# A change to a kernel

A Trainium2 kernel in Tile for eight cores. Each change is traced through the code before it is run; then its result is given, and at the end why.

## The reference

~~~python
import numpy as np
import jax
import jax.numpy as jnp
def _softmax(x, axis=-1):
    return jax.nn.softmax(x, axis=axis)
def _gelu(x):
    return jax.nn.gelu(x, approximate=True)
def _silu(x):
    return jax.nn.silu(x)
def _sigmoid(x):
    return jax.nn.sigmoid(x)
def _layernorm(x, axis=-1, eps=1e-05):
    m = jnp.mean(x, axis=axis, keepdims=True)
    v = jnp.var(x, axis=axis, keepdims=True)
    return (x - m) / jnp.sqrt(v + eps)
def _scatter_add(tgt, idx, src, axis=0):
    return tgt.at[idx].add(src)
def _segment_sum(src, seg, n):
    return jax.ops.segment_sum(src, seg, n)
kernel_name = 'mk_adaln_d1_jaxref_r8_c58ec4'
def setup_float32(seed: int=0):
    np.random.seed(seed)
    _w = jnp.asarray
    def _L0_attn_setup():
        import jax, jax.numpy as jnp
        import numpy as np
        N_HEADS = 16
        HIDDEN = 128
        HEAD_DIM = 64
        BSZ = 4
        SEQ = 128
        SCALE = HEAD_DIM ** (-0.5)
        key = jax.random.key(0)
        k_x, k_q, k_k, k_v, k_o = jax.random.split(key, 5)
        s = HIDDEN ** (-0.5)
        return {'x': jax.random.normal(k_x, (BSZ, SEQ, HIDDEN), dtype=jnp.float32), 'wq': jax.random.normal(k_q, (N_HEADS * HEAD_DIM, HIDDEN), dtype=jnp.float32) * s, 'wk': jax.random.normal(k_k, (N_HEADS * HEAD_DIM, HIDDEN), dtype=jnp.float32) * s, 'wv': jax.random.normal(k_v, (N_HEADS * HEAD_DIM, HIDDEN), dtype=jnp.float32) * s, 'wo': jax.random.normal(k_o, (HIDDEN, N_HEADS * HEAD_DIM), dtype=jnp.float32) * s}
    _L0_attn_in = _L0_attn_setup()
    def _L0_ffn_setup():
        import jax, jax.numpy as jnp
        import numpy as np
        B, T, C = (2, 128, 128)
        H = 512
        E_R, E_S, K = (8, 2, 2)
        def _rmsnorm(x, g):
            eps = jnp.finfo(x.dtype).eps
            return x * jax.lax.rsqrt(jnp.mean(x * x, axis=-1, keepdims=True) + eps) * g
        def _experts_mlp(x, g, W1, b1, W2, b2):
            xn = _rmsnorm(x, g)
            h = jnp.einsum('btc,ech->bteh', xn, W1) + b1
            h = jax.nn.gelu(h, approximate=False)
            return jnp.einsum('bteh,ehc->btec', h, W2) + b2
        key = jax.random.key(0)
        ks = jax.random.split(key, 12)
        s = 0.02
        return {'u': jax.random.normal(ks[0], (B, T, C), dtype=jnp.float32), 'g_shared': jnp.ones((C,), jnp.float32), 'W1_s': jax.random.normal(ks[1], (E_S, C, H), jnp.float32) * s, 'b1_s': jax.random.normal(ks[2], (E_S, H), jnp.float32) * s, 'W2_s': jax.random.normal(ks[3], (E_S, H, C), jnp.float32) * s, 'b2_s': jax.random.normal(ks[4], (E_S, C), jnp.float32) * s, 'g_routed': jnp.ones((C,), jnp.float32), 'W1_r': jax.random.normal(ks[5], (E_R, C, H), jnp.float32) * s, 'b1_r': jax.random.normal(ks[6], (E_R, H), jnp.float32) * s, 'W2_r': jax.random.normal(ks[7], (E_R, H, C), jnp.float32) * s, 'b2_r': jax.random.normal(ks[8], (E_R, C), jnp.float32) * s, 'centroids': jax.random.normal(ks[9], (C, E_R), jnp.float32) * s}
    _L0_ffn_in = _L0_ffn_setup()
    _L0_c = _w((lambda *s: np.random.randn(*s).astype(np.float32) * 0.05)(8, 128))
    _L0_wmod = _w((lambda *s: np.random.randn(*s).astype(np.float32) * 0.05)(128, 6 * 128) * 128 ** (-0.5))
    _d = {'L0_attn_x': _L0_attn_in['x'], 'L0_attn_wq': _L0_attn_in['wq'], 'L0_attn_wk': _L0_attn_in['wk'], 'L0_attn_wv': _L0_attn_in['wv'], 'L0_attn_wo': _L0_attn_in['wo'], 'L0_ffn_g_shared': _L0_ffn_in['g_shared'], 'L0_ffn_W1_s': _L0_ffn_in['W1_s'], 'L0_ffn_b1_s': _L0_ffn_in['b1_s'], 'L0_ffn_W2_s': _L0_ffn_in['W2_s'], 'L0_ffn_b2_s': _L0_ffn_in['b2_s'], 'L0_ffn_g_routed': _L0_ffn_in['g_routed'], 'L0_ffn_W1_r': _L0_ffn_in['W1_r'], 'L0_ffn_b1_r': _L0_ffn_in['b1_r'], 'L0_ffn_W2_r': _L0_ffn_in['W2_r'], 'L0_ffn_b2_r': _L0_ffn_in['b2_r'], 'L0_ffn_centroids': _L0_ffn_in['centroids'], 'L0_c': _L0_c, 'L0_wmod': _L0_wmod}
    _x0 = _d['L0_attn_x']
    _d['L0_attn_x'] = jax.random.normal(jax.random.fold_in(jax.random.key(0), 1), (8, 512, 128), dtype=_x0.dtype)
    del _x0
    return _d
def reference_float32(L0_attn_x, L0_attn_wq, L0_attn_wk, L0_attn_wv, L0_attn_wo, L0_ffn_g_shared, L0_ffn_W1_s, L0_ffn_b1_s, L0_ffn_W2_s, L0_ffn_b2_s, L0_ffn_g_routed, L0_ffn_W1_r, L0_ffn_b1_r, L0_ffn_W2_r, L0_ffn_b2_r, L0_ffn_centroids, L0_c, L0_wmod):
    def _L0_attn_ref(x, wq, wk, wv, wo):
        import jax, jax.numpy as jnp
        import numpy as np
        N_HEADS = 16
        HIDDEN = 128
        HEAD_DIM = 64
        BSZ = 4
        SEQ = 128
        SCALE = HEAD_DIM ** (-0.5)
        bsz, seqlen, _ = x.shape
        xq = jnp.einsum('bsh,oh->bso', x, wq)
        xk = jnp.einsum('bsh,oh->bso', x, wk)
        xv = jnp.einsum('bsh,oh->bso', x, wv)
        xq = xq.reshape(bsz, N_HEADS, seqlen, HEAD_DIM)
        xk = xk.reshape(bsz, N_HEADS, seqlen, HEAD_DIM)
        xv = xv.reshape(bsz, N_HEADS, seqlen, HEAD_DIM)
        scores = jnp.einsum('bhid,bhjd->bhij', xq, xk) * SCALE
        scores = jax.nn.softmax(scores, axis=-1)
        out = jnp.einsum('bhij,bhjd->bhid', scores, xv)
        out = out.reshape(bsz, seqlen, N_HEADS * HEAD_DIM)
        return jnp.einsum('bso,ho->bsh', out, wo)
    def _L0_ffn_ref(u, g_shared, W1_s, b1_s, W2_s, b2_s, g_routed, W1_r, b1_r, W2_r, b2_r, centroids):
        import jax, jax.numpy as jnp
        import numpy as np
        B, T, C = (2, 128, 128)
        H = 512
        E_R, E_S, K = (8, 2, 2)
        def _rmsnorm(x, g):
            eps = jnp.finfo(x.dtype).eps
            return x * jax.lax.rsqrt(jnp.mean(x * x, axis=-1, keepdims=True) + eps) * g
        def _experts_mlp(x, g, W1, b1, W2, b2):
            xn = _rmsnorm(x, g)
            h = jnp.einsum('btc,ech->bteh', xn, W1) + b1
            h = jax.nn.gelu(h, approximate=False)
            return jnp.einsum('bteh,ehc->btec', h, W2) + b2
        h_s = _experts_mlp(u, g_shared, W1_s, b1_s, W2_s, b2_s).sum(axis=-2)
        scores = jax.nn.sigmoid(u @ centroids)
        gpk, i_topk = jax.lax.top_k(scores, K)
        gk = gpk / scores.sum(axis=-1, keepdims=True)
        routed_all = _experts_mlp(u, g_routed, W1_r, b1_r, W2_r, b2_r)
        routed_topk = jnp.take_along_axis(routed_all, i_topk[..., None], axis=2)
        h_r = (gk[..., None] * routed_topk).sum(axis=-2)
        return u + h_s + h_r
    x = L0_attn_x
    mod = (_silu(L0_c) @ L0_wmod).reshape(L0_c.shape[0], 6, 1, -1)
    sa, ca, ga, sb, cb, gb = (mod[:, 0], mod[:, 1], mod[:, 2], mod[:, 3], mod[:, 4], mod[:, 5])
    ga = (2 * (ga >= 0) - 1) * jnp.maximum(jnp.abs(ga), 0.25)
    gb = (2 * (gb >= 0) - 1) * jnp.maximum(jnp.abs(gb), 0.25)
    h = _layernorm(x, axis=-1) * (1 + ca) + sa
    x = x + ga * _L0_attn_ref(h, L0_attn_wq, L0_attn_wk, L0_attn_wv, L0_attn_wo)
    h = _layernorm(x, axis=-1) * (1 + cb) + sb
    x = x + gb * _L0_ffn_ref(h, L0_ffn_g_shared, L0_ffn_W1_s, L0_ffn_b1_s, L0_ffn_W2_s, L0_ffn_b2_s, L0_ffn_g_routed, L0_ffn_W1_r, L0_ffn_b1_r, L0_ffn_W2_r, L0_ffn_b2_r, L0_ffn_centroids)
    return x
_drawn_inputs = setup_float32
def setup_float32(seed=0):
    import zlib
    import numpy as np
    out = dict(_drawn_inputs(seed))
    spreads = {'L0_ffn_g_shared': (1.0, 0.6), 'L0_ffn_g_routed': (1.0, 0.6)}
    factors = {'L0_ffn_W1_s': 2.922,
     'L0_ffn_b1_s': 8.0,
     'L0_ffn_W2_s': 2.837,
     'L0_ffn_b2_s': 8.0,
     'L0_ffn_W1_r': 8.0,
     'L0_ffn_b1_r': 8.0,
     'L0_ffn_W2_r': 8.0,
     'L0_ffn_b2_r': 44.843,
     'L0_ffn_centroids': 8.0}
    for name, (base, spread) in spreads.items():
        noise = np.random.default_rng([zlib.crc32(name.encode()), seed]).standard_normal(out[name].shape)
        drawn = base * np.exp(spread * noise) if base else spread * noise
        out[name] = jnp.asarray(drawn.astype(out[name].dtype))
    for name, factor in factors.items():
        out[name] = (out[name] * factor).astype(out[name].dtype)
    return out
def setup_inputs():
    return {k: jnp.asarray(v).astype(jnp.bfloat16) for k, v in setup_float32(0).items()}
def reference(**inputs):
    out = reference_float32(**{k: v.astype(jnp.float32) for k, v in inputs.items()})
    return jax.tree.map(lambda v: v.astype(jnp.bfloat16), out)
~~~

## The kernel

This version passes the check below. Parts that the changes do not touch are left out, as marked.

~~~python
from contextlib import ExitStack
from concourse import mybir, bass
import concourse.tile as tile
from concourse.masks import make_identity
from concourse.replica_groups import CoreAddress, get_dma_mask_from_physical, logical_to_physical_core_id
AF = mybir.ActivationFunctionType
ALU = mybir.AluOpType
BF = mybir.dt.bfloat16
F32 = mybir.dt.float32
ET = mybir.EngineType
SHIFT = -40.0
PSUM = bass.MemoryType.PSUM
def input_shard_spec():
    b = ("core_a", "core_b", "hbm")
    return {"L0_attn_x": (b, None, None), "L0_c": (b, None)}
def bc(ap, shape):
    return ap.broadcast_to(shape)
def kernel(tc, ins, outs):
    nc = tc.nc
    out = outs[0]
    V, A, G, T = nc.vector, nc.scalar, nc.gpsimd, nc.tensor
    with ExitStack() as es:
        cp = es.enter_context(tc.tile_pool(name="const", bufs=1))
        wp = es.enter_context(tc.tile_pool(name="work", bufs=2))
        es.enter_context(tc.manual_schedule(engines={ET.PE, ET.Activation, ET.DVE, ET.Pool}))
        xin = ins["L0_attn_x"]
        X0 = cp.tile([128, 128], BF, name="X0")
        X1 = cp.tile([128, 3, 128], BF, name="X1")
        col = cp.tile([128, 3], BF, name="col")
        W3 = [cp.tile([128, 8, 128], BF, name=f"W{i}") for i in range(3)]
        wmA = cp.tile([128, 256], BF, name="wmA")
        wmB = cp.tile([128, 512], BF, name="wmB")
        wo = cp.tile([128, 1024], BF, name="wo")
        b1t = cp.tile([10, 512], BF, name="b1t")
        b2 = cp.tile([10, 128], BF, name="b2")
        cen = cp.tile([128, 8], BF, name="cen")
        W1 = cp.tile([128, 10, 512], BF, name="W1")
        W2 = cp.tile([128, 10, 4, 128], BF, name="W2")
        def xg(g):
            return X0[:] if g == 0 else X1[:, g - 1, :]
        def qkv(i, k):
            return dict(out=W3[i][:], in_=ins[k].rearrange("(b p) c -> p b c" if i == 2 else "(p b) c -> p b c", b=8))
        nc.sync.dma_start(out=X0[:], in_=xin[0].rearrange("(h q p) c -> q h p c", h=2, q=4)[0])
        nc.scalar.dma_start(out=col[:, 0:1], in_=ins["L0_c"].rearrange("a c -> c a"))
        G.dma_start(out=wmA[:], in_=ins["L0_wmod"][:, 0:256])
# ... lines 46 to 48 left out
        for hf in range(2):
            nc.sync.dma_start(out=X1[64 * hf:64 * hf + 64], in_=xin[0, 256 * hf + 64:256 * hf + 256, :].rearrange("(g p) c -> p g c", p=64))
        nc.sync.dma_start(out=wmB[:], in_=ins["L0_wmod"][:, 256:768])
        nc.sync.dma_start(out=wo[:], in_=ins["L0_attn_wo"][:, :])
        nc.sync.dma_start(out=col[:, 1:2], in_=ins["L0_ffn_g_shared"][:].rearrange("(c a) -> c a", a=1))
        nc.sync.dma_start(out=col[:, 2:3], in_=ins["L0_ffn_g_routed"][:].rearrange("(c a) -> c a", a=1))
        nc.sync.dma_start(out=cen[:], in_=ins["L0_ffn_centroids"][:, :])
        nc.sync.dma_start(out=b1t[0:2, :], in_=ins["L0_ffn_b1_s"][:, :])
        nc.sync.dma_start(out=b1t[2:10, :], in_=ins["L0_ffn_b1_r"][:, :])
        nc.sync.dma_start(out=W1[:, 0:2], in_=ins["L0_ffn_W1_s"].rearrange("e c h -> c e h"))
        nc.sync.dma_start(out=W1[:, 2:10], in_=ins["L0_ffn_W1_r"].rearrange("e c h -> c e h"))
        nc.sync.dma_start(out=W2[:, 0:2], in_=ins["L0_ffn_W2_s"].rearrange("e (p k) c -> p e k c", k=4))
        nc.sync.dma_start(out=W2[:, 2:10], in_=ins["L0_ffn_W2_r"].rearrange("e (p k) c -> p e k c", k=4))
        nc.sync.dma_start(out=b2[0:8, :], in_=ins["L0_ffn_b2_r"][:, :])
        nc.sync.dma_start(out=b2[8:10, :], in_=ins["L0_ffn_b2_s"][:, :])
        b1k = cp.tile([128, 3, 128], BF, name="b1k")
        G.memset(b1k[:], 0.0)
        nc.sync.dma_start(out=b1k[0:4, 0, :], in_=ins["L0_ffn_b1_s"][0].rearrange("(p k) -> k p", k=4))
        for e in range(2):
            nc.sync.dma_start(out=b1k[0:4, e + 1, :], in_=ins["L0_ffn_b1_r"][e].rearrange("(p k) -> k p", k=4))
        A.preload_act_table_set("natural_log_exp_and_others")
        warm = cp.tile([128, 512], BF, name="warm")
        V.memset(warm[:], 0.0)
        idf = cp.tile([128, 128], F32, name="idf")
        make_identity(nc, idf[:])
        idb = cp.tile([128, 128], BF, name="idb")
        G.tensor_copy(idb[:], idf[:])
        mhalf = cp.tile([128, 3, 1], F32, name="mhalf")
        G.memset(mhalf[:], -0.5)
        ebase = cp.tile([128, 8], F32, name="ebase")
        G.memset(ebase[:], 2.718281828459045)
        hT, QT, KT, VA, OT = [], [], [], [], []
        for g in range(4):
            hT.append(cp.tile([128, 128], BF, name=f"hT{g}"))
            QT.append(cp.tile([128, 2, 16, 32], BF, name=f"QT{g}"))
            KT.append(cp.tile([128, 2, 16, 32], BF, name=f"KT{g}"))
            VA.append(cp.tile([128, 2, 2, 4, 65], BF, name=f"VA{g}"))
            OT.append(cp.tile([128, 8, 128], BF, name=f"OT{g}"))
            G.memset(VA[g][:, :, :, :, 64:65], 1.0)
        WT = [cp.tile([128, 1024], BF, name=f"WT{i}") for i in range(3)]
        WoT = cp.tile([128, 8, 128], BF, name="WoT")
        mrow = cp.tile([128, 4, 128], F32, name="mrow")
        gbb = cp.tile([128, 128], BF, name="gbb")
        saca = cp.tile([128, 2], F32, name="saca")
        b1T = cp.tile([128, 4, 10], F32, name="b1T")
        cenf = cp.tile([128, 8], F32, name="cenf")
        Rall = cp.tile([128, 8, 2, 4, 1], F32, name="Rall")
        xT = cp.tile([128, 512], BF, name="xT")
        lg = cp.tile([128, 4, 8], F32, name="lg")
        pw = cp.tile([128, 4, 8], F32, name="pw")
        nl = cp.tile([128, 4, 8], F32, name="nl")
        bounce = nc.dram_tensor("bounce", [512, 128], F32)
        base4 = cp.tile([128, 4, 128], F32, name="base4")
        bs4 = cp.tile([128, 4, 128], F32, name="bs4")
        psI = tc.tile_pool(name="psI", bufs=1, space=PSUM)
        pi_ = psI.__enter__()
        bk = [pi_.tile([128, 512], F32, name=f"bk{i}") for i in range(8)]
        def mt(shape, dt, name):
            return pm_.tile(shape, dt, tag="m", name=name)
        def small(name, n=1):
            return wp.tile([128, n], F32, tag=name, name=name)
        def rstd_pool(var, eps, tag):
            e, r = small(tag + "e"), small(tag + "r")
            G.tensor_scalar(e[:], var, eps, None, op0=ALU.add)
            G.tensor_tensor(r[:], e[:], mhalf[:, 0], op=ALU.pow)
            return r
        def rstd_act(var, eps, tag):
            e, r = small(tag + "e"), small(tag + "r")
            A.activation(e[:], var, AF.Ln, bias=eps)
            A.activation(r[:], e[:], AF.Exp, scale=-0.5)
            return r
        def stats(x, mv):
            st = small("bs6", 6)
            V.bn_stats(st[:], x)
            V.bn_aggr(mv, st[:])
        def ln1_t(g, xn):
            pt = mt([128, 128], BF, "pt")
            T.transpose(pt[:], xn[:], idb[:])
            return pt
        def ln1_b(g, pt):
            V.tensor_scalar(hT[g][:], pt[:], saca[:, 1:2], saca[:, 0:1], op0=ALU.mult, op1=ALU.add)
        def wtr(i, pa, pb):
            for b in range(8):
                T.transpose((pa if b < 5 else pb)[:, 128 * (b % 5):128 * (b % 5) + 128], W3[i][:, b, :], idb[:])
        def wev(i, pa, pb):
            for cp_, p, lo, n in ((V.tensor_copy, pa, 0, 5), (A.copy, pb, 5, 3)):
                cp_(WT[i][:].rearrange("h (c b q) -> h b c q", b=8, c=16)[:, lo:lo + n], p[:, 0:128 * n].rearrange("h (b c q) -> h b c q", b=n, c=16))
        def qkm(g, i, half, pq):
            for c in range(8):
                pos = 4 * (c % 2) + c // 2
                for hf in range(2):
                    T.matmul(pq[64 * hf:64 * hf + 64, 64 * pos:64 * pos + 64], lhsT=WT[i][:, 64 * (8 * half + c):64 * (8 * half + c) + 64],
                             rhs=hT[g][:, 64 * hf:64 * hf + 64], start=True, stop=True)
        def qkc(g, i, half, pq, copy, pp=slice(0, 2), lo=0, hi=8):
            copy((QT, KT)[i][g][:, pp, 8 * half + lo:8 * half + hi, :], pq[:].rearrange("p (c q t) -> p q c t", c=8, q=2)[:, pp, lo:hi, :])
        def qk(g, i, half, copy):
            pq = mt([128, 512], F32, "pq")
            qkm(g, i, half, pq)
            qkc(g, i, half, pq, copy)
        def vproj(g, hf, copy):
            wv = WT[2][:].rearrange("p (i j r) -> p i j r", i=2, j=4)
            pv = mt([128, 512], F32, "pv")
            for pp in range(2):
                for j in range(4):
                    T.matmul(pv[32 * j:32 * j + 32, 256 * pp:256 * pp + 256], lhsT=hT[g][:, 64 * hf + 32 * pp:64 * hf + 32 * pp + 32],
                             rhs=wv[:, :, j, :], start=True, stop=True, tile_position=(0, 32 * j))
            copy(VA[g][:, hf, :, :, 0:64], pv[:].rearrange("p (a b d) -> p a b d", a=2, b=4))
        VS = {}
        def vfull(g, hf, copy):
            if hf == 0:
                VS[g] = wp.tile([128, 16, 65], BF, tag="VS", name="VS")
# ... lines 160 to 164 left out
            if hf == 2:
                vb = nc.dram_tensor(f"vb{g}", [128, 1040], BF)
# ... lines 167 to 171 left out
        def S_(n):
            q, jb = n // 4, n % 4
            g, pp = q // 2, q % 2
            S = St[n] = ps_.tile([128, 2, 512], F32, tag="s", name="S")
            for hd in range(2):
                T.matmul(S[:, hd, :], lhsT=KT[g][64 * hd:64 * hd + 64, pp, 4 * jb:4 * jb + 4, :],
                         rhs=QT[g][64 * hd:64 * hd + 64, pp, :, :], start=True, stop=True)
        def E_(n):
            P = Pt[n] = wp.tile([128, 2, 512], BF, tag="P", name="P", bufs=6)
            A.activation(P[:], St.pop(n)[:], AF.Exp, scale=0.125, bias=SHIFT)
        def AV_(n):
            q, jb = n // 4, n % 4
            g, pp = q // 2, q % 2
            if jb == 0:
                Ot[q] = po_.tile([128, 2, 512], F32, tag="o", name="O")
            P = Pt.pop(n)
            O = Ot[q][:, :, 0:260].rearrange("p h (b d) -> p h b d", b=4)
            if n > 26 and jb < 3:
                T.matmul(Ot[q][:, 0, 260:512], lhsT=idb[:], rhs=warm[:, 0:252], start=(jb == 0), stop=False, skip_group_check=True)
            for hd in range(2):
                for ib in range(4):
                    T.matmul(O[:, hd, ib, :], lhsT=P[:, hd, 128 * ib:128 * ib + 128], rhs=VA[g][:, hd, pp, jb, :],
                             start=(jb == 0 and ib == 0 and not (n > 26 and hd == 0)), stop=(jb == 3 and ib == 3), skip_group_check=True)
            if jb == 3:
                norm(q)
        Ons = {}
        def norm(q):
            O = Ot.pop(q)[:, :, 0:260].rearrange("p h (b d) -> p h b d", b=4)
            V.reciprocal(Rall[:, q], O[:, :, :, 64:65])
            On = Ons[q] = wp.tile([128, 2, 4, 64], BF, tag="On", name="On", bufs=4)
            V.tensor_mul(On[:], O[:, :, :, 0:64], bc(Rall[:, q], [128, 2, 4, 64]))
        def otr(q):
            g, pp = q // 2, q % 2
            pT = mt([128, 2, 2, 128], BF, "pT")
            for hd in range(2):
                for i2 in range(2):
                    T.transpose(pT[:, hd, i2, :], Ons[q][:, hd, 2 * i2:2 * i2 + 2, :], idb[:])
            dst = OT[g][:].rearrange("p k (h q t) -> p h k q t", h=2, q=2)[:, :, :, pp, :]
            V.tensor_copy(dst, pT[:].rearrange("p h i (c t) -> p h (i c) t", c=4))
        st = [dict() for _ in range(4)]
        def post1(g):
            py = st[g]["py"] = mt([128, 128], F32, "py")
            T.matmul(py[:], lhsT=idb[:], rhs=xg(g), start=True, stop=False)
            for k in range(8):
                T.matmul(py[:], lhsT=OT[g][:, k, :], rhs=WoT[:, k, :], start=False, stop=(k == 7))
        def post2(g):
            py = st[g]["py"]
            mv = small("mv", 2)
            stats(py[:], mv[:])
            x1 = st[g]["x1"] = wp.tile([128, 128], F32, tag="x1", name="x1")
            V.tensor_copy(x1[:], py[:])
            r = rstd_pool(mv[:, 1:2], 1e-5, "b")
            u = st[g]["u"] = wp.tile([128, 128], F32, tag="u", name="u")
            G.tensor_scalar(u[:], x1[:], mv[:, 0:1], r[:], op0=ALU.subtract, op1=ALU.mult)
            G.tensor_mul(u[:], u[:], mrow[:, 2, :])
            G.tensor_add(u[:], u[:], mrow[:, 1, :])
        def msq(u, eps=0.0):
            junk = wp.tile([128, 128], F32, tag="junk", name="junk")
            ms = small("ms")
            V.tensor_tensor_reduce(junk[:], u[:], u[:], 1.0 / 128, eps, op0=ALU.mult, op1=ALU.add, accum_out=ms[:])
            return ms
        def post3(g):
            u = st[g]["u"]
            r2 = rstd_pool(msq(u)[:], 1.1920929e-07, "c")
            ur = st[g]["ur"] = wp.tile([128, 128], BF, tag="ur", name="ur")
            G.tensor_scalar(ur[:], u[:], r2[:], None, op0=ALU.mult)
        def post4(g, copy=V.tensor_copy):
            pt = mt([128, 128], BF, "ptu")
            T.transpose(pt[:], st[g]["ur"][:], idb[:])
            copy(xT[:].rearrange("c (h q t) -> c h q t", h=2, q=4)[:, :, g, :], pt[:].rearrange("c (h t) -> c h t", h=2))
        def post5(g):
            u, x1 = st[g]["u"], st[g]["x1"]
            pu = mt([128, 128], F32, "pu")
            T.transpose(pu[:], u[:], idf[:])
            uT = st[g]["uT"] = wp.tile([128, 128], F32, tag="uT", name="uT")
            V.tensor_copy(uT[:], pu[:])
            if g < 3:
                base(g)
        def post45(g):
            p = mt([128, 256], F32, "p45")
            pt, pu = p[:, 0:64].bitcast(BF), p[:, 128:256]
            T.transpose(pt, st[g]["ur"][:], idb[:])
            T.transpose(pu, st[g]["u"][:], idf[:])
            uT = st[g]["uT"] = wp.tile([128, 128], F32, tag="uT", name="uT")
            V.tensor_copy(xT[:].rearrange("c (h q t) -> c h q t", h=2, q=4)[:, :, g, :], pt.rearrange("c (h t) -> c h t", h=2))
            V.tensor_copy(uT[:], pu)
            base(g)
        def base(g):
            u, x1 = st[g]["u"], st[g]["x1"]
            G.tensor_mul(bs4[:, g], u[:], mrow[:, 3, :])
            G.tensor_add(bs4[:, g], bs4[:, g], x1[:])
        def rebase():
            for hf in range(2):
                nc.sync.dma_start(out=bounce[256 * hf:256 * hf + 256, :].rearrange("(q t) c -> t q c", q=4), in_=bs4[64 * hf:64 * hf + 64])
            nc.sync.dma_start(out=base4[:], in_=bounce[:, :].rearrange("(p t) c -> p t c", t=4))
        def post6(g):
            pl = mt([128, 8], F32, "pl")
            T.matmul(pl[:], lhsT=st[g]["uT"][:], rhs=cenf[:], start=True, stop=True)
            V.tensor_copy(lg[:, g, :], pl[:])
            V.tensor_scalar(nl[:, g, :], lg[:, g, :], -1.0, 87.0, op0=ALU.mult, op1=ALU.min)
            if g == 0:
                later.append(lambda: A.activation(pw[:, 0, :], nl[:, 0, :], AF.Exp))
        def pwr(g):
            G.tensor_tensor(pw[:, g, :], ebase[:], nl[:, g, :], op=ALU.pow)
        def chain1(g):
            py = st[g]["py"]
            mv = small("mv", 2)
            stats(py[:], mv[:])
            r = rstd_pool(mv[:, 1:2], 1e-5, "b")
            tt = wp.tile([128, 128], F32, tag="tt", name="tt")
            V.scalar_tensor_tensor(tt[:], in0=py[:], scalar=mv[:, 0:1], in1=mrow[:, 2, :], op0=ALU.subtract, op1=ALU.mult)
            x1 = st[g]["x1"] = wp.tile([128, 128], F32, tag="x1", name="x1")
            V.tensor_copy(x1[:], py[:])
            st[g]["tt"], st[g]["r"] = tt, r
        def chain2(g):
            u = st[g]["u"] = wp.tile([128, 128], F32, tag="u", name="u")
            V.scalar_tensor_tensor(u[:], in0=st[g]["tt"][:], scalar=st[g]["r"][:], in1=mrow[:, 1, :], op0=ALU.mult, op1=ALU.add)
            r2 = st[g]["r2"] = small("cr")
            G.tensor_tensor(r2[:], msq(u, 1.1920929e-07)[:], mhalf[:, 0], op=ALU.pow)
        def chain3(g):
            ur = st[g]["ur"] = wp.tile([128, 128], BF, tag="ur", name="ur")
            V.tensor_scalar(ur[:], st[g]["u"][:], st[g]["r2"][:], None, op0=ALU.mult)
        def warmup(k, n=512):
            for _ in range(k):
                T.matmul(bk[7][:, 0:n], lhsT=warm[:, 0:128], rhs=warm[:, 0:n], start=True, stop=True)
        warmup(7)
        mv0 = cp.tile([128, 2], F32, name="mv0")
# ... lines 299 to 302 left out
        shl = cp.tile([128, 2], BF, name="shl")
        V.tensor_scalar(cf[:], col[:, 0:1], -87.0, None, op0=ALU.max)
        A.activation(sl[:], cf[:], AF.Exp, scale=-1.0)
        xn0 = wp.tile([128, 128], BF, tag="xn0", name="xn0")
# ... lines 307 to 340 left out
        pm_ = es.enter_context(tc.tile_pool(name="psM", bufs=2, space=PSUM, reuse_waits="tile"))
        psO = tc.tile_pool(name="psO", bufs=1, space=PSUM, reuse_waits="tile", side="right")
        po_ = psO.__enter__()
        psS = tc.tile_pool(name="psS", bufs=2, space=PSUM, reuse_waits="tile")
        ps_ = psS.__enter__()
        def wvt():
            p2 = mt([128, 1024], BF, "pw2")
            for b in range(8):
                T.transpose(p2[:, 128 * b:128 * b + 128], W3[2][:, b, :], idb[:])
            V.tensor_copy(WT[2][:], p2[:])
# ... lines 351 to 353 left out
        bg = {n: [] for n in range(33)}
        mvs = cp.tile([128, 3, 2], F32, name="mvs")
        r13 = cp.tile([128, 3, 1], F32, name="r13")
        xns = [cp.tile([128, 128], BF, name=f"xn{g}") for g in range(1, 4)]
        def ln1_next(gs, E):
            for g in gs:
                stats(X1[:, g, :], mvs[:, g, :])
            r = r13[:, gs[0]:gs[-1] + 1]
            G.tensor_scalar(r, mvs[:, gs[0]:gs[-1] + 1, 1:2], 1e-5, None, op0=ALU.add)
            G.tensor_tensor(r, r, mhalf[:, 0:len(gs)], op=ALU.pow)
            return lambda: [E.tensor_scalar(xns[g][:], X1[:, g, :], mvs[:, g, 0:1], r13[:, g], op0=ALU.subtract, op1=ALU.mult) for g in gs]
        def late_const():
            prow = mt([128, 512], F32, "prow")
            for q in range(2):
                T.matmul(prow[:], lhsT=bc(shl[:, q:q + 1], [128, 128]), rhs=wmB[:], start=(q == 0), stop=(q == 1))
            return prow
        def late_sign():
            for k in (0, 3):
                m = mrow[:, k, :]
                ge = wp.tile([128, 128], F32, tag="ge", name="ge")
                lt = wp.tile([128, 128], F32, tag="lt", name="lt")
                hi = wp.tile([128, 128], F32, tag="hi", name="hi")
                lo = wp.tile([128, 128], F32, tag="lo", name="lo")
# ... lines 377 to 385 left out
        def late_b1():
            p = mt([128, 4, 10], BF, "pb1")
            for k in range(4):
                T.transpose(p[:, k, :], b1t[:].rearrange("e (p k) -> e k p", k=4)[:, k, :], idb[0:10, 0:10])
            V.tensor_copy(b1T[:], p[:])
            G.tensor_copy(cenf[:], cen[:])
        def w1s(e0, e1):
            V.tensor_scalar(W1[:, e0:e1], W1[:, e0:e1], col[:, 1 + (e0 >= 2):2 + (e0 >= 2)], None, op0=ALU.mult)
        def w2s(e):
            V.tensor_mul(W2[:, e], W2[:, e], bc(gbb[:].rearrange("p (a c) -> p a c", a=1), [128, 4, 128]))
        def w2p(e):
            G.tensor_mul(W2[:, e], W2[:, e], bc(gbb[:].rearrange("p (a c) -> p a c", a=1), [128, 4, 128]))
        def b2s():
            G.tensor_mul(b2[:], b2[:], gbb[0:10, :])
        def add(n, f, *a):
            bg[n].append(lambda: f(*a))
        def hTn(g):
            ln1_b(g, ln1_t(g, xns[g - 1]))
        def ga_wo(h):
            p = mt([128, 512], BF, "pwo")
            for k in range(4):
                T.transpose(p[:, 128 * k:128 * k + 128], wo[:, 512 * h + 128 * k:512 * h + 128 * k + 128], idb[:])
            V.tensor_mul(WoT[:, 4 * h:4 * h + 4], p[:].rearrange("p (k c) -> p k c", k=4), bc(mrow[:, 0:1, :], [128, 4, 128]))
        C = V.tensor_copy
        later = []
        def D(dst, src):
            later.append(lambda: A.copy(dst, src))
        ctx = {}
# ... lines 414 to 442 left out
        add(18, vfull, 3, 2, None)
        add(18, w1s, 0, 1)
        add(19, qk, 3, 0, 0, C)
        add(19, w1s, 2, 3)
        add(20, qk, 3, 0, 1, D)
        add(21, qk, 3, 1, 0, C)
        add(22, w1s, 3, 4)
        add(23, qk, 3, 1, 1, C)
        for q in range(7):
            bg[4 * q + 6 - (q == 5) + (q == 6) + (q == 0)].insert(0, lambda q=q: otr(q))
        for g, t in enumerate(((17, 18, 20, 21, 23, 27), (24, 25, 26, 27, 28, None), (26, 27, 28, 29, None, None))):
            add(t[0], post1, g)
            bg[t[1]].insert(0, lambda g=g: chain1(g))
            add(t[2], chain2, g)
            add(t[3], chain3, g)
            if t[4]:
                bg[t[4]].insert(len(bg[t[4]]) * (g == 0), lambda g=g: post45(g))
            if t[5]:
                add(t[5], post6, g)
# ... lines 462 to 474 left out
        for n in range(32):
# ... lines 476 to 484 left out
            for k in avs.get(n, []):
                AV_(k)
            for f in bg[n]:
                f()
        psS.__exit__(None, None, None)
        psH = es.enter_context(tc.tile_pool(name="psH", bufs=3, space=PSUM, reuse_waits="tile"))
        psX = es.enter_context(tc.tile_pool(name="psX", bufs=1, space=PSUM, reuse_waits="tile"))
        acc = cp.tile([128, 4, 128], F32, name="acc")
        G4 = cp.tile([128, 4, 10], F32, name="G4")
        gT = cp.tile([10, 512], F32, name="gT")
        gTb = cp.tile([10, 512], BF, name="gTb")
        GTs, Ys = {}, {}
        ORD = [0, 2, 3, 4, 5, 6, 7, 8, 9, 1]
        def up(i, lo=0, hi=256, rep=1):
            e, hb = ORD[i // 4], i % 4
            if i not in GTs:
                GTs[i] = wp.tile([128, 512], BF, tag="gl", name="gl", bufs=8)[:]
            n = hi - lo
            H = psH.tile([128, 2, n], F32, tag="h", name="H")
            for _ in range(rep):
                T.matmul(H[:], lhsT=W1[:, e, :].rearrange("c (p k) -> c k p", k=4)[:, hb, :],
                         rhs=xT[:].rearrange("c (h t) -> c h t", h=2)[:, :, lo:hi], start=True, stop=True)
            if n == 192:
                A.activation(GTs[i][:, 0:384].rearrange("p (q h t) -> p h q t", q=3, h=2), H[:].rearrange("p h (q t) -> p h q t", q=3), AF.Gelu, bias=b1T[:, hb, e:e + 1])
            else:
                A.activation(GTs[i].rearrange("p (h t) -> p h t", h=2)[:, :, lo:hi], H[:], AF.Gelu, bias=b1T[:, hb, e:e + 1])
        Ht, Yh = {}, {}
        def last_bias(k):
            H = Ht[k] = psH.tile([128, 4, 2, 64], F32, tag="h", name="H")
            T.matmul(H[:].rearrange("c k h t -> c k (h t)"), lhsT=b1k[:, k, :], rhs=bc(idb[:, 0:4].rearrange("p (k a) -> p k a", a=1), [128, 4, 128]),
                     start=True, stop=False, skip_group_check=True)
        def last_up(k):
            H = Ht[k]
            for hb in range(4):
                T.matmul(H[:, hb], lhsT=W1[:, ORD[k], :].rearrange("c (p k) -> c k p", k=4)[:, hb, :],
                         rhs=xT[:].rearrange("c (h t) -> c h t", h=2)[:, :, 192:256], start=False, stop=(hb == 3), skip_group_check=True)
            A.activation(G0[k][:, :, 384:512].rearrange("p k (h t) -> p k h t", h=2), H[:], AF.Gelu)
        def down_g(i, gs):
            k, hb = i // 4, i % 4
            if k not in Yh:
                Yh[k] = psX.tile([128, 4, 128], F32, name="Yx") if k == 2 else psY.tile([128, 4, 128], F32, tag="y", name="Y")
            for g in gs:
                T.matmul(Yh[k][:, g, :], lhsT=G0[k][:, hb, 128 * g:128 * g + 128], rhs=W2[:, ORD[k], hb, :],
                         start=(hb == 0 and g == 0), stop=(hb == 3 and g == 3), skip_group_check=True)
        def combine_g(k, gt):
            if k == 0:
                V.tensor_add(bs4[:], bs4[:], Yh[0][:])
                return
            for g in range(4):
                V.scalar_tensor_tensor(bs4[:, g], in0=Yh[k][:, g, :], scalar=gt[:, g, ORD[k] - 2:ORD[k] - 1], in1=bs4[:, g], op0=ALU.mult, op1=ALU.add)
        def down(i):
            k, hb = i // 4, i % 4
            e = ORD[k]
            if hb == 0:
                Ys[k] = mt([128, 4, 128], F32, "Ym") if k == 3 else psY.tile([128, 4, 128], F32, tag="y", name="Y")
            for t in range(4):
                T.matmul(Ys[k][:, t, :], lhsT=GTs[i].rearrange("h (p t) -> h t p", t=4)[:, t, :], rhs=W2[:, e, hb, :],
                         start=(hb == 0 and t == 0), stop=(hb == 3 and t == 3), skip_group_check=True)
        def router():
            sc = wp.tile([128, 4, 8], F32, tag="sc", name="sc")
            m8 = wp.tile([128, 4, 8], F32, tag="m8", name="m8")
            mk = wp.tile([128, 4, 8], F32, tag="mk", name="mk")
            sm = wp.tile([128, 4, 1], F32, tag="sm", name="sm")
            gt = wp.tile([128, 4, 10], F32, tag="gt", name="gt")
            V.memset(gt[:, :, 8:10], 1.0)
            for g in range(4):
                V.max(m8[:, g, :], lg[:, g, :])
            V.tensor_tensor(mk[:], lg[:], bc(m8[:, :, 1:2], [128, 4, 8]), op=ALU.is_ge)
            V.tensor_scalar(sc[:], pw[:], 1.0, None, op0=ALU.add)
            V.reciprocal(sc[:], sc[:])
            V.reduce_sum(sm[:], sc[:], axis=mybir.AxisListType.X)
            V.tensor_mul(mk[:], mk[:], sc[:])
            V.reciprocal(sm[:], sm[:])
            V.tensor_mul(gt[:, :, 0:8], mk[:], bc(sm[:], [128, 4, 8]))
            return gt
        def router1(gt):
            pg = mt([10, 4, 128], F32, "pg")
            for g in range(4):
                T.transpose(pg[:, g, :], gt[:, g, :], idf[:])
            V.tensor_copy(gT[:].rearrange("e (h q t) -> e q h t", h=2, q=4), pg[:].rearrange("e q (h t) -> e q h t", h=2))
            G.tensor_copy(gTb[:], gT[:])
        def router2():
            p4 = mt([128, 4, 10], F32, "p4")
            for t in range(4):
                T.transpose(p4[:, t, :], gT[:].rearrange("e (p t) -> e t p", t=4)[:, t, :], idf[0:10, 0:10])
            V.tensor_copy(G4[:], p4[:])
        def bias2():
            pb = mt([128, 4, 128], F32, "pb")
            for t in range(4):
                T.matmul(pb[:, t, :], lhsT=gTb[:].rearrange("e (p t) -> e t p", t=4)[:, t, :], rhs=b2[:], start=True, stop=True)
            V.tensor_add(acc[:], acc[:], pb[:])
        def combine(k, first=True):
            e = ORD[k]
            if first and k == 3:
                V.tensor_mul(acc[:], Ys[k][:], bc(G4[:, :, e - 2:e - 1], [128, 4, 128]))
                return
            for t in range(4):
                V.scalar_tensor_tensor(acc[:, t, :], in0=Ys[k][:, t, :], scalar=G4[:, t, e - 2:e - 1], in1=acc[:, t, :], op0=ALU.mult, op1=ALU.add)
        ones = cp.tile([128, 1], BF, name="ones")
        G.memset(ones[:], 1.0)
        okh = cp.tile([128, 64], BF, name="okh")
        okl = cp.tile([128, 64], BF, name="okl")
        cnt = cp.tile([1, 1], F32, name="cnt")
        flag = cp.tile([1, 1], mybir.dt.int32, name="flag")
        def guard0():
            R = Rall[:].rearrange("p q h b a -> p (q h b a)")
            G.tensor_scalar(okh[:], R, 1e25, None, op0=ALU.is_le)
            G.tensor_scalar(okl[:], R, 1e-30, None, op0=ALU.is_ge)
            G.tensor_mul(okh[:], okh[:], okl[:])
        def guard1():
            pk = guard["pk"] = mt([1, 64], F32, "pk")
            T.matmul(pk[:], lhsT=ones[:], rhs=okh[:], start=True, stop=True)
        def guard2():
            V.reduce_sum(cnt[:], guard["pk"][:], axis=mybir.AxisListType.X)
            V.tensor_scalar(flag[:], cnt[:], 8191.5, None, op0=ALU.is_lt)
        guard = {}
        NE = 12
        G0 = [cp.tile([128, 4, 512], BF, name=f"G0_{k}") for k in range(3)]
        for i in range(NE):
            GTs[i] = G0[i // 4][:, i % 4, :]
        AV_(31)
        A.preload_act_table_set("gelu_and_others")
        post4(2, A.copy)
        for i in range(3):
            up(i, 0, 192)
        otr(7)
        up(3, 0, 192)
        post5(2)
        pwr(1)
        up(4, 0, 192)
        post1(3)
        chain1(3)
        w1s(5, 6)
        psO.__exit__(None, None, None)
        psY = es.enter_context(tc.tile_pool(name="psY", bufs=2, space=PSUM, side="right", reuse_waits="tile"))
        for i in range(5, NE):
            up(i, 0, 192)
            if i == 5:
                chain2(3)
                post6(2)
            if i == 8:
                w1s(6, 7)
            down_g(i - 5, range(3))
        chain3(3)
        last_bias(0)
        down_g(NE - 5, range(3))
        post4(3)
        post5(3)
        pwr(2)
        last_bias(1)
        last_up(0)
        post6(3)
        pwr(3)
        base(3)
        last_bias(2)
        last_up(1)
        down_g(NE - 4, range(3))
        last_up(2)
        L = 3
        gt = router()
        guard0()
        for i in range(NE, 40 + L):
            if i < 40:
                up(i)
            if i == NE:
                for j in range(NE - 3, NE):
                    down_g(j, range(3))
            if i < NE + 3:
                for hb in range(4):
                    down_g(4 * (i - NE) + hb, (3,))
            else:
                down(i - L)
            k = (i - L) // 4
            if (i - L) % 4 == 1:
                if k + 2 < 10:
                    w2s(ORD[k + 2])
                if k + 4 < 10:
                    w1s(ORD[k + 4], ORD[k + 4] + 1)
            if i == NE + 4:
                router1(gt)
                combine_g(0, gt)
            if i == NE + 6:
                router2()
                combine_g(1, gt)
                combine(3)
            if i == NE + 7:
                combine_g(2, gt)
                rebase()
            if i == 33:
                guard1()
            if i == 36:
                guard2()
            if i == 30:
                bias2()
            if (i - L) % 4 == 3:
                if 3 < k < 9:
                    combine(k)
                if k == 6:
                    V.tensor_add(acc[:], acc[:], base4[:])
        OBf = cp.tile([128, 4, 128], BF, name="OBf")
        def final():
            V.tensor_add(OBf[:], Ys[9][:], acc[:])
        final()
        def exact_pair(q):
            g, pp = q // 2, q % 2
            On = Ons[q] = wp.tile([128, 2, 4, 64], BF, tag="On", name="On", bufs=4)
            mx, ls = small("mx", 8), small("ls", 8)
            def score(k):
                hs = slice(64 * (k // 4), 64 * (k // 4) + 64)
                S = psH.tile([128, 512], F32, tag="h", name="Sx")
                T.matmul(S[:], lhsT=QT[g][hs, pp, 4 * (k % 4):4 * (k % 4) + 4, :], rhs=KT[g][hs, pp, :, :], start=True, stop=True)
                return S
# ... lines 697 to 699 left out
            O = mt([128, 8, 64], F32, "Ox")
            for k in range(8):
                P = wp.tile([128, 512], BF, tag="Px", name="Px")
# ... lines 703 to 706 left out
                PT = wp.tile([128, 4, 128], BF, tag="PTx", name="PTx")
# ... lines 708 to 714 left out
        def exact():
            for g in range(4):
# ... lines 717 to 721 left out
                chain3(g)
                post4(g)
                post5(g)
                post6(g)
                if g > 0:
                    pwr(g)
                if g == 3:
                    base(g)
            for f in later:
                f()
            later.clear()
            rebase()
            gt = router()
            router1(gt)
            router2()
            GTs.clear()
            for k in range(10):
                for hb in range(4):
                    up(4 * k + hb)
                for hb in range(4):
                    down(4 * k + hb)
                if k == 0:
                    V.tensor_add(acc[:], Ys[0][:], base4[:])
                    bias2()
                elif k < 9:
# ... lines 747 to 751 left out
        NC = 4
        every = [cp.tile([128, 8, 512], BF, name=f"every{h}") for h in range(NC)]
# ... lines 754 to 772 left out
~~~

## The check

Each version is built for the chip and then run in the instruction-level simulator with its race detector on. The run must end, and the outputs must be finite and agree with the reference within bounds. A version can fail by a data race, a semaphore race, a deadlock, NaN or inf, wrong values, a read of memory that it has not written, or a refusal by the build. The simulator fills memory that was never written with NaN and refuses most reads of bytes that still belong to an earlier tile. Tile gives a tile its slot at its first write; tiles of one tag take their slots in the order in which the code first writes them, while other ready work may be reordered; a deadlock over slots is found when the kernel is built.

## Change 1, to the kernel above

~~~diff
--- before.py
+++ after.py
@@ -61,10 +61,10 @@
         nc.sync.dma_start(out=W2[:, 2:10], in_=ins["L0_ffn_W2_r"].rearrange("e (p k) c -> p e k c", k=4))
         nc.sync.dma_start(out=b2[0:8, :], in_=ins["L0_ffn_b2_r"][:, :])
         nc.sync.dma_start(out=b2[8:10, :], in_=ins["L0_ffn_b2_s"][:, :])
-        b1k = cp.tile([128, 3, 128], BF, name="b1k")
+        b1k = cp.tile([128, 4, 128], BF, name="b1k")
         G.memset(b1k[:], 0.0)
         nc.sync.dma_start(out=b1k[0:4, 0, :], in_=ins["L0_ffn_b1_s"][0].rearrange("(p k) -> k p", k=4))
-        for e in range(2):
+        for e in range(3):
             nc.sync.dma_start(out=b1k[0:4, e + 1, :], in_=ins["L0_ffn_b1_r"][e].rearrange("(p k) -> k p", k=4))
         A.preload_act_table_set("natural_log_exp_and_others")
         warm = cp.tile([128, 512], BF, name="warm")
@@ -97,8 +97,10 @@
         lg = cp.tile([128, 4, 8], F32, name="lg")
         pw = cp.tile([128, 4, 8], F32, name="pw")
         nl = cp.tile([128, 4, 8], F32, name="nl")
+        gbounce = nc.dram_tensor("gbounce", [512, 10], F32)
         bounce = nc.dram_tensor("bounce", [512, 128], F32)
         base4 = cp.tile([128, 4, 128], F32, name="base4")
+        hs4 = cp.tile([128, 4, 128], F32, name="hs4")
         bs4 = cp.tile([128, 4, 128], F32, name="bs4")
         psI = tc.tile_pool(name="psI", bufs=1, space=PSUM)
         pi_ = psI.__enter__()
@@ -200,12 +202,18 @@
             V.reciprocal(Rall[:, q], O[:, :, :, 64:65])
             On = Ons[q] = wp.tile([128, 2, 4, 64], BF, tag="On", name="On", bufs=4)
             V.tensor_mul(On[:], O[:, :, :, 0:64], bc(Rall[:, q], [128, 2, 4, 64]))
+        st7 = {}
         def otr(q):
-            g, pp = q // 2, q % 2
-            pT = mt([128, 2, 2, 128], BF, "pT")
+            otr_t(q)
+            otr_c(q)
+        def otr_t(q):
+            pT = st7["pT"] = mt([128, 2, 2, 128], BF, "pT")
             for hd in range(2):
                 for i2 in range(2):
                     T.transpose(pT[:, hd, i2, :], Ons[q][:, hd, 2 * i2:2 * i2 + 2, :], idb[:])
+        def otr_c(q):
+            g, pp = q // 2, q % 2
+            pT = st7["pT"]
             dst = OT[g][:].rearrange("p k (h q t) -> p h k q t", h=2, q=2)[:, :, :, pp, :]
             V.tensor_copy(dst, pT[:].rearrange("p h i (c t) -> p h (i c) t", c=4))
         st = [dict() for _ in range(4)]
@@ -247,7 +255,7 @@
             V.tensor_copy(uT[:], pu[:])
             if g < 3:
                 base(g)
-        def post45(g):
+        def post45(g, b=True):
             p = mt([128, 256], F32, "p45")
             pt, pu = p[:, 0:64].bitcast(BF), p[:, 128:256]
             T.transpose(pt, st[g]["ur"][:], idb[:])
@@ -255,14 +263,15 @@
             uT = st[g]["uT"] = wp.tile([128, 128], F32, tag="uT", name="uT")
             V.tensor_copy(xT[:].rearrange("c (h q t) -> c h q t", h=2, q=4)[:, :, g, :], pt.rearrange("c (h t) -> c h t", h=2))
             V.tensor_copy(uT[:], pu)
-            base(g)
+            if b:
+                base(g)
         def base(g):
             u, x1 = st[g]["u"], st[g]["x1"]
             G.tensor_mul(bs4[:, g], u[:], mrow[:, 3, :])
             G.tensor_add(bs4[:, g], bs4[:, g], x1[:])
-        def rebase():
+        def rebase(b):
             for hf in range(2):
-                nc.sync.dma_start(out=bounce[256 * hf:256 * hf + 256, :].rearrange("(q t) c -> t q c", q=4), in_=bs4[64 * hf:64 * hf + 64])
+                nc.sync.dma_start(out=bounce[256 * hf:256 * hf + 256, :].rearrange("(q t) c -> t q c", q=4), in_=b[64 * hf:64 * hf + 64])
             nc.sync.dma_start(out=base4[:], in_=bounce[:, :].rearrange("(p t) c -> p t c", t=4))
         def post6(g):
             pl = mt([128, 8], F32, "pl")
@@ -448,8 +457,8 @@
         add(21, qk, 3, 1, 0, C)
         add(22, w1s, 3, 4)
         add(23, qk, 3, 1, 1, C)
-        for q in range(7):
-            bg[4 * q + 6 - (q == 5) + (q == 6) + (q == 0)].insert(0, lambda q=q: otr(q))
+        for q in range(6):
+            bg[4 * q + 6 - (q == 5) + (q == 0)].insert(0, lambda q=q: otr(q))
         for g, t in enumerate(((17, 18, 20, 21, 23, 27), (24, 25, 26, 27, 28, None), (26, 27, 28, 29, None, None))):
             add(t[0], post1, g)
             bg[t[1]].insert(0, lambda g=g: chain1(g))
@@ -491,7 +500,6 @@
         psX = es.enter_context(tc.tile_pool(name="psX", bufs=1, space=PSUM, reuse_waits="tile"))
         acc = cp.tile([128, 4, 128], F32, name="acc")
         G4 = cp.tile([128, 4, 10], F32, name="G4")
-        gT = cp.tile([10, 512], F32, name="gT")
         gTb = cp.tile([10, 512], BF, name="gTb")
         GTs, Ys = {}, {}
         ORD = [0, 2, 3, 4, 5, 6, 7, 8, 9, 1]
@@ -522,21 +530,21 @@
         def down_g(i, gs):
             k, hb = i // 4, i % 4
             if k not in Yh:
-                Yh[k] = psX.tile([128, 4, 128], F32, name="Yx") if k == 2 else psY.tile([128, 4, 128], F32, tag="y", name="Y")
+                Yh[k] = mt([128, 4, 128], F32, "Ym") if k == 3 else psX.tile([128, 4, 128], F32, name="Yx") if k == 2 else psY.tile([128, 4, 128], F32, tag="y", name="Y")
             for g in gs:
                 T.matmul(Yh[k][:, g, :], lhsT=G0[k][:, hb, 128 * g:128 * g + 128], rhs=W2[:, ORD[k], hb, :],
                          start=(hb == 0 and g == 0), stop=(hb == 3 and g == 3), skip_group_check=True)
         def combine_g(k, gt):
             if k == 0:
-                V.tensor_add(bs4[:], bs4[:], Yh[0][:])
+                V.tensor_copy(hs4[:], Yh[0][:])
                 return
             for g in range(4):
-                V.scalar_tensor_tensor(bs4[:, g], in0=Yh[k][:, g, :], scalar=gt[:, g, ORD[k] - 2:ORD[k] - 1], in1=bs4[:, g], op0=ALU.mult, op1=ALU.add)
+                V.scalar_tensor_tensor(hs4[:, g], in0=Yh[k][:, g, :], scalar=gt[:, g, ORD[k] - 2:ORD[k] - 1], in1=hs4[:, g], op0=ALU.mult, op1=ALU.add)
         def down(i):
             k, hb = i // 4, i % 4
             e = ORD[k]
             if hb == 0:
-                Ys[k] = mt([128, 4, 128], F32, "Ym") if k == 3 else psY.tile([128, 4, 128], F32, tag="y", name="Y")
+                Ys[k] = psY.tile([128, 4, 128], F32, tag="y", name="Y")
             for t in range(4):
                 T.matmul(Ys[k][:, t, :], lhsT=GTs[i].rearrange("h (p t) -> h t p", t=4)[:, t, :], rhs=W2[:, e, hb, :],
                          start=(hb == 0 and t == 0), stop=(hb == 3 and t == 3), skip_group_check=True)
@@ -558,16 +566,16 @@
             V.tensor_mul(gt[:, :, 0:8], mk[:], bc(sm[:], [128, 4, 8]))
             return gt
         def router1(gt):
-            pg = mt([10, 4, 128], F32, "pg")
+            for hf in range(2):
+                nc.sync.dma_start(out=gbounce[256 * hf:256 * hf + 256, :].rearrange("(q t) e -> t q e", q=4), in_=gt[64 * hf:64 * hf + 64])
+            nc.sync.dma_start(out=G4[:], in_=gbounce[:, :].rearrange("(p t) e -> p t e", t=4))
+            gtb = ctx["gtb"] = wp.tile([128, 4, 10], BF, tag="gtb", name="gtb")
+            G.tensor_copy(gtb[:], gt[:])
+        def router2():
+            pg = mt([10, 4, 128], BF, "pg")
             for g in range(4):
-                T.transpose(pg[:, g, :], gt[:, g, :], idf[:])
-            V.tensor_copy(gT[:].rearrange("e (h q t) -> e q h t", h=2, q=4), pg[:].rearrange("e q (h t) -> e q h t", h=2))
-            G.tensor_copy(gTb[:], gT[:])
-        def router2():
-            p4 = mt([128, 4, 10], F32, "p4")
-            for t in range(4):
-                T.transpose(p4[:, t, :], gT[:].rearrange("e (p t) -> e t p", t=4)[:, t, :], idf[0:10, 0:10])
-            V.tensor_copy(G4[:], p4[:])
+                T.transpose(pg[:, g, :], ctx["gtb"][:, g, :], idb[:])
+            V.tensor_copy(gTb[:].rearrange("e (h q t) -> e q h t", h=2, q=4), pg[:].rearrange("e q (h t) -> e q h t", h=2))
         def bias2():
             pb = mt([128, 4, 128], F32, "pb")
             for t in range(4):
@@ -575,7 +583,7 @@
             V.tensor_add(acc[:], acc[:], pb[:])
         def combine(k, first=True):
             e = ORD[k]
-            if first and k == 3:
+            if first and k == 4:
                 V.tensor_mul(acc[:], Ys[k][:], bc(G4[:, :, e - 2:e - 1], [128, 4, 128]))
                 return
             for t in range(4):
@@ -598,15 +606,18 @@
             V.reduce_sum(cnt[:], guard["pk"][:], axis=mybir.AxisListType.X)
             V.tensor_scalar(flag[:], cnt[:], 8191.5, None, op0=ALU.is_lt)
         guard = {}
-        NE = 12
-        G0 = [cp.tile([128, 4, 512], BF, name=f"G0_{k}") for k in range(3)]
+        NE = 16
+        G0 = [cp.tile([128, 4, 512], BF, name=f"G0_{k}") for k in range(4)]
         for i in range(NE):
             GTs[i] = G0[i // 4][:, i % 4, :]
+        post4(2)
         AV_(31)
         A.preload_act_table_set("gelu_and_others")
-        post4(2, A.copy)
-        for i in range(3):
-            up(i, 0, 192)
+        up(0, 0, 192)
+        otr_t(6)
+        up(1, 0, 192)
+        otr_c(6)
+        up(2, 0, 192)
         otr(7)
         up(3, 0, 192)
         post5(2)
@@ -617,41 +628,52 @@
         w1s(5, 6)
         psO.__exit__(None, None, None)
         psY = es.enter_context(tc.tile_pool(name="psY", bufs=2, space=PSUM, side="right", reuse_waits="tile"))
-        for i in range(5, NE):
+        D = 5
+        for i in range(5, 12):
             up(i, 0, 192)
             if i == 5:
                 chain2(3)
                 post6(2)
             if i == 8:
                 w1s(6, 7)
-            down_g(i - 5, range(3))
+            down_g(i - D, range(3))
         chain3(3)
-        last_bias(0)
-        down_g(NE - 5, range(3))
-        post4(3)
-        post5(3)
+        up(12, 0, 192)
+        down_g(12 - D, range(3))
+        post45(3, False)
         pwr(2)
-        last_bias(1)
-        last_up(0)
+        up(13, 0, 192)
+        down_g(13 - D, range(3))
         post6(3)
         pwr(3)
         base(3)
+        up(14, 0, 192)
+        last_bias(0)
+        up(15, 0, 192)
+        down_g(14 - D, range(3))
+        last_up(0)
+        last_bias(1)
+        last_up(1)
+        down_g(15 - D, range(3))
         last_bias(2)
-        last_up(1)
-        down_g(NE - 4, range(3))
         last_up(2)
-        L = 3
+        down_g(16 - D, range(3))
+        last_bias(3)
+        last_up(3)
+        L = 4
         gt = router()
         guard0()
         for i in range(NE, 40 + L):
             if i < 40:
                 up(i)
-            if i == NE:
-                for j in range(NE - 3, NE):
-                    down_g(j, range(3))
-            if i < NE + 3:
+            if i < NE + 4:
+                down_g(i - NE + 12, range(3))
                 for hb in range(4):
                     down_g(4 * (i - NE) + hb, (3,))
+                if i == NE:
+                    combine_g(0, gt)
+                    w2s(ORD[4])
+                    w1s(ORD[6], ORD[6] + 1)
             else:
                 down(i - L)
             k = (i - L) // 4
@@ -660,21 +682,22 @@
                     w2s(ORD[k + 2])
                 if k + 4 < 10:
                     w1s(ORD[k + 4], ORD[k + 4] + 1)
+            if i == NE + 2:
+                router1(gt)
+                combine_g(1, gt)
+            if i == NE + 3:
+                combine_g(2, gt)
             if i == NE + 4:
-                router1(gt)
-                combine_g(0, gt)
-            if i == NE + 6:
+                combine_g(3, gt)
+                G.tensor_add(hs4[:], hs4[:], bs4[:])
+                rebase(hs4)
+            if i == 29:
                 router2()
-                combine_g(1, gt)
-                combine(3)
-            if i == NE + 7:
-                combine_g(2, gt)
-                rebase()
             if i == 33:
                 guard1()
             if i == 36:
                 guard2()
-            if i == 30:
+            if i == 32:
                 bias2()
             if (i - L) % 4 == 3:
                 if 3 < k < 9:
@@ -730,7 +753,7 @@
             for f in later:
                 f()
             later.clear()
-            rebase()
+            rebase(bs4)
             gt = router()
             router1(gt)
             router2()
~~~

### Trace

1. The diff, hunk by hunk.
   - `b1k` gains a fourth slot, and its loader runs over `range(3)`.
   - DRAM tensor `gbounce` [512,10] and SBUF tile `hs4` are new.
   - `otr` splits into `otr_t` and `otr_c`, sharing `st7["pT"]`.
   - `post45` gets `b`; `rebase` gets a source tile.
   - `otr(6)` leaves `bg[31]` for the tail.
   - `gT` goes. `Yh[3]` takes tag "m", and `Ys[3]` no longer does.
   - `combine_g` targets `hs4`.
   - `router1` becomes DMAs plus `gtb`; `router2` becomes bf16 transposes.
   - `combine` starts `acc` at k=4.
   - `NE`=16, `G0` has four tiles, `D = 5`, `L = 4`, and the tail order changes.

2. Bias slot. `last_bias(3)` reads `b1k[:, 3, :]` for `ORD[3]` = 4, which is routed expert 2. The loader with e=2 fills `b1k[0:4, 3, :]` from `L0_ffn_b1_r[2]`. The memset covers rows 4 to 127 of the wider tile. Values agree.

3. `D = 5` rebinds a name that was a function. Could a later call find an integer? `add(20, qk, 3, 0, 1, D)` stores the function object in `*a`, and the `bg` lists run before the rebinding. The printed tail uses only `i - D` arithmetic. The inside of `exact` is partly left out and is not guessed at.

4. `otr(6)` moved. `Ons[6]` and `Ons[7]` must both live: tag "On" has 4 slots, so q=7 reuses the slot of q=3, long since transposed. `otr_t(6)` stores pT, `otr_c(6)` reads it, and only then does `otr(7)` replace the entry. `post1(3)`, which reads `OT[3]`, still follows both.

5. Tag "m" (2 banks) in the early tail: post4(2) pt, pT(6), pT(7), pu, py(3), pl(2), p45(3), pl(3). pT(7) needs pt released. The DVE copy of `post4(2)` is queued before norm(7), so nothing in front of it waits on pT(7). Each later tile is drained by a DVE copy or `chain1` before the second tile after it. No cycle.
   - `up(0, 0, 192)` reads `xT` groups 0 to 2; `post4(2)` wrote group 2 before it, from `chain3(2)` at n=29.

6. `post45(3, False)` needs "ur" and "u" of g=3, set by `chain3(3)` and `chain2(3)` earlier. It writes `xT` group 3 and `uT`, while `base(3)` comes later. `last_up` therefore has columns 192:256, and `post6(3)` has `uT`.

7. Tag "h" with 3 banks: up(14), bias(0), up(15), bias(1), bias(2), bias(3). bias(1) takes up(14)'s bank, drained by its Gelu. bias(2) takes up(15)'s, drained by its Gelu. bias(3) takes bias(0)'s after `last_up(0)`, traced before it. ACT order is up(14), up(15), last_up(0), last_up(1), and so on, so each drain precedes the tile that needs it.

8. `down_g` coverage. Loop i=5..11 gives 0..6; then 7, 8, 9, 10, 11 in the tail; the main loop gives `i - NE + 12` = 12..15. Group 3 of k=0..3 is issued at i=16..19. All 16 blocks times 4 groups appear once.
   - Yh[3] opens with start at hb=0, g=0 at i=16. As the Trainium skill's PSUM page states, that first matmul clears the bank's written bits, so group 3's first write at i=19 overwrites its own columns and later ones add. The stop falls on hb=3, g=3, last.
   - Group 3 reads `G0[k][:, hb, 384:512]`, written by `last_up(k)`; groups 0 to 2 read columns 0:384, written by the `n == 192` branch in (q h t) order. Both are written for all four k.

9. Does Yh[3] holding an "m" bank from i=16 to `combine_g(3)` at i=20 starve anyone? The old `router1` and `router2` wanted "m" there. Now `router1` takes none, and the next "m" tile is `pg` at i=29. Then come `pb` at 32 and `pk` at 33, read at 36. Two banks suffice.
   - Tag "y": Yh[0], Yh[1], then Ys[4] at i=20 after `combine_g(0)` at 16, and Ys[5] at i=24 after `combine_g(1)` at 18. Ys[6] at 28 follows `combine(4)` at 23.

10. Scaling. Does the changed phase skip an expert? The old loop scaled `ORD[4]` of W2 and `ORD[6]` of W1 at i=12. The new one starts at i-L=12, so the first `%4 == 1` hit is i=17 with k=3, giving W2 `ORD[5]` and W1 `ORD[7]`. The skipped pair is supplied by `w2s(ORD[4])` and `w1s(ORD[6], ORD[6] + 1)` at i==NE, ahead of down(16) at 20 and up(24). The last W1 hit is k=5 at i=25, `ORD[9]` = 1. Scaling of expert 4 lies in left-out lines before the tail, ahead of up(12) in both versions.

11. Gates by DMA. Row written is 256h+64q+t; row read is 4p+t. The removed path put 256h+64q+t into `gT` columns and transposed columns 4p+t, so `G4` holds the same. `gbounce` is written whole before the read, and Tile orders accesses to it as for `bounce`. `G4` is first read by `combine(4)` at i=23, after `router1` at 18.
   - `gtb` is bf16, `pg` is bf16, identity `idb` is bf16, so transpose output matches input. Runs of 128 elements begin on 4-byte boundaries, as the PSUM page requires for bf16 transposes. The rounding is that which `gTb` had. `router2` at 29 precedes `bias2` at 32. Pool touches only SBUF here.

12. Sum. `hs4` begins as a copy of Yh[0], then gains k=1,2,3 by columns 0, 1, 2 of `gt`. Pool then adds `bs4` at i=20, when all four `base` calls are done, and `rebase(hs4)` follows. `acc` is set by k=4 at 23, gains 5 to 8, `base4` at k=6 (i=31), the bias at 32, and Ys[9] in `final`. Every expert enters once.
   - In the fallback, `rebase(bs4)` takes a fresh `bs4`, `router1` sets `ctx["gtb"]` before `router2`, and printed calls fit the new signatures.

13. Space: `G0` adds 4 KiB, `hs4` 2 KiB, `b1k` a quarter, less 2 KiB for `gT`. The full total cannot be formed from the printed lines. Tag "gl" with 8 slots covers L=4, five live tiles.

14. Weighing. No fault emerged. The riskiest new access is the `G4` read of `gbounce`, closed by the tracked DRAM dependency and matching row maps; next is Yh[3]'s long hold of an "m" bank, closed by `router2` moving to i=29. The remaining doubt is in unseen lines and the space total. The forecast is that the version will pass.

Verdict before the run: it passes the check (chance of passing: 86 in 100).

### Result

The version passed the check.

## Why change 1 passed

A near version gave wrong values:

~~~text
AssertionError: relative error 5.996250e-01 > 2e-2
assert 0.599625032227806 < 0.02
~~~

From that version to this one:

~~~diff
--- before.py
+++ after.py
@@ -673,4 +673,6 @@
                 if i == NE:
                     combine_g(0, gt)
+                    w2s(ORD[4])
+                    w1s(ORD[6], ORD[6] + 1)
             else:
                 down(i - L)
~~~

The place that could break most easily is the weight scaling when `NE` goes from 12 to 16 and `L` from 3 to 4. In the main loop the scaling, the two calls under `if i == NE:` apart, fires only at `(i - L) % 4 == 1`. With `i` starting at 16, `i - L` starts at 12, so the first hit is i=17 with k=3: `w2s(ORD[5])` and `w1s(ORD[7], ...)`. Before the change the first hit was i=12 with `i - L` = 9, k=2, which gave `w2s(ORD[4])` and `w1s(ORD[6], ...)`. The step k=2 no longer occurs inside the loop.

The lines under `if i == NE:` supply that pair: `w2s(ORD[4])` puts `gbb` on the W2 of `ORD[4]` = 5 before `down(16)` at i=20, and `w1s(ORD[6], ORD[6] + 1)` puts the norm weight on the W1 of `ORD[6]` = 7 before `up(24)`.

The near version differs in those two lines alone. Its message is a relative error of 5.996250e-01 against 2e-2: finite values, as expected from one routed expert used without its output gate and another without its `g_routed` factor. Nothing races or hangs, and the unscaled weights are loaded bytes. The rule that decides is the code's own loop arithmetic; how much each missing call contributes was not run separately.

On a chip. No chip run of this version is shown, and a pass in the simulator leaves that open.

The trace in hindsight. Step 10 decided it: it asked "Does the changed phase skip an expert?", recounted the loop and named the two lines that close it. Step 14 ranked the `G4` read and the long hold of the "m" bank as riskiest instead, though the near failure was in step 10.

Step 10's count of the old loop holds: with L=3, i=12 gives `i - L` = 9, `9 % 4` = 1 and k = 9 // 4 = 2, so the hit that scaled `ORD[4]` of W2 and `ORD[6]` of W1 is at i=12.

Step 10 also leaned on left-out lines for expert 4. The pass settles the doubts of step 14 about space and, for the simulator, about those unseen lines that the run executed.

To carry over. When a loop's start or lag is changed, list the trips on which each modulo-guarded side task fires before and after, and find who does the tasks whose trip has dropped out.
